# A change to a kernel

A Trainium2 kernel in raw Bass. Each change is traced through the code before it is run; then its result is given, and at the end why.

## The inputs

From the reference program:

~~~python
kernel_name = 'mk_seq_postln_d1_jaxref_r8_5b0756'
_drawn_inputs = setup_inputs
def setup_inputs(seed: int=0):
    np.random.seed(seed)
    _w = jnp.asarray
    def _L0_attn_setup():
        import jax, jax.numpy as jnp
        import numpy as np
        import math
        D_MODEL, D_C, D_R, NH = (128, 128, 32, 16)
        HD = D_MODEL // NH
        B, T = (2, 256)
        def _rope_tables(T, d_R):
            inv_freq = 1.0 / 10000.0 ** (jnp.arange(0, d_R, 2, dtype=jnp.float32) / d_R)
            t = jnp.arange(T, dtype=jnp.float32)
            freqs = jnp.outer(t, inv_freq)
            return (jnp.cos(freqs), jnp.sin(freqs))
        def _rotary_apply(x, cos, sin):
            d = x.shape[-1]
            x1, x2 = (x[..., :d // 2], x[..., d // 2:])
            return jnp.concatenate([x1 * cos - x2 * sin, x2 * cos + x1 * sin], axis=-1)
        key = jax.random.key(seed)
        ks = jax.random.split(key, 8)
        s = lambda fan_in: 1.0 / math.sqrt(fan_in)
        return {'x': jax.random.normal(ks[0], (B, T, D_MODEL), jnp.float32), 'W_kv_down': jax.random.normal(ks[1], (D_MODEL, D_C), jnp.float32) * s(D_MODEL), 'W_k_up': jax.random.normal(ks[2], (D_C, D_MODEL), jnp.float32) * s(D_C), 'W_v_up': jax.random.normal(ks[3], (D_C, D_MODEL), jnp.float32) * s(D_C), 'W_q': jax.random.normal(ks[4], (D_MODEL, D_MODEL), jnp.float32) * s(D_MODEL), 'W_q_rope': jax.random.normal(ks[5], (D_MODEL, D_R), jnp.float32) * s(D_MODEL), 'W_k_rope': jax.random.normal(ks[6], (D_C, D_R), jnp.float32) * s(D_C), 'W_o': jax.random.normal(ks[7], (D_MODEL, D_MODEL), jnp.float32) * s(D_MODEL)}
    _L0_attn_in = _L0_attn_setup()
    def _L0_ffn_setup():
        import jax, jax.numpy as jnp
        import numpy as np
        TOP_K = 2
        def _gelu(x):
            return jax.nn.gelu(x, approximate=False)
        key = jax.random.key(seed)
        ks = jax.random.split(key, 6)
        B, S, D, F, E = (2, 256, 128, 256, 8)
        sc_g = 1.0 / np.sqrt(D)
        def xav(k, shape, fan_in, fan_out):
            lim = np.sqrt(6.0 / (fan_in + fan_out))
            return jax.random.uniform(k, shape, jnp.float32, -lim, lim)
        return {'x': jax.random.normal(ks[0], (B, S, D), jnp.float32), 'Wg': xav(ks[1], (D, E), D, E), 'Wu': xav(ks[2], (E, D, F), D, F), 'Wd': xav(ks[3], (E, F, D), F, D), 'W1': xav(ks[4], (D, F), D, F), 'W2': xav(ks[5], (F, D), F, D)}
    _L0_ffn_in = _L0_ffn_setup()
    _d = {'L0_attn_x': _L0_attn_in['x'], 'L0_attn_W_kv_down': _L0_attn_in['W_kv_down'], 'L0_attn_W_k_up': _L0_attn_in['W_k_up'], 'L0_attn_W_v_up': _L0_attn_in['W_v_up'], 'L0_attn_W_q': _L0_attn_in['W_q'], 'L0_attn_W_q_rope': _L0_attn_in['W_q_rope'], 'L0_attn_W_k_rope': _L0_attn_in['W_k_rope'], 'L0_attn_W_o': _L0_attn_in['W_o'], 'L0_ffn_Wg': _L0_ffn_in['Wg'], 'L0_ffn_Wu': _L0_ffn_in['Wu'], 'L0_ffn_Wd': _L0_ffn_in['Wd'], 'L0_ffn_W1': _L0_ffn_in['W1'], 'L0_ffn_W2': _L0_ffn_in['W2']}
    _x0 = _d['L0_attn_x']
    _d['L0_attn_x'] = jax.random.normal(jax.random.fold_in(jax.random.key(seed), 1), (32, 256, 128), dtype=_x0.dtype)
    del _x0
    return _d
def setup_inputs(seed=0):
    import zlib
    import numpy as np
    out = dict(_drawn_inputs(seed))
    spreads = {}
    factors = {}
    for name, (base, spread) in spreads.items():
        noise = np.random.default_rng([zlib.crc32(name.encode()), seed]).standard_normal(out[name].shape)
        drawn = base * np.exp(spread * noise) if base else spread * noise
        out[name] = jnp.asarray(drawn.astype(out[name].dtype))
    for name, factor in factors.items():
        out[name] = (out[name] * factor).astype(out[name].dtype)
    return out
~~~

## The kernel

This version passes the check below. Parts that the changes do not touch are left out, as marked.

~~~python
from contextlib import ExitStack
import numpy as np
import concourse.bass as bass
from concourse import mybir
ALU = mybir.AluOpType
ACT = mybir.ActivationFunctionType
F32 = mybir.dt.float32
F16 = mybir.dt.float16
BF16 = mybir.dt.bfloat16
U32 = mybir.dt.uint32
AX_X = mybir.AxisListType.X
P = 128
NB, T, D = 32, 256, 128
NT = T // P
NH, HD, DR = 16, 8, 32
NE, F = 8, 256
NF = F // P
NX = NE + 1
EPS = 1e-5
SCORE_SCALE = 1.0 / float(np.sqrt(HD + DR))
X_SCALE, W_SCALE = 16.0, 64.0
UNSCALE = 1.0 / (X_SCALE * W_SCALE)
ROPE_ROWS = 3 * DR
QK_ROWS = ROPE_ROWS + 3 * HD
STACK_ROWS = QK_ROWS + 2
QUADS = [[3 * j + i for j in range(4)] for i in range(3)] + [[12 + j for j in range(4)]]
SUMCOL = HD
P_RING = 6
HI, LO = 0, 1
HID_RING = 3
N_GROUPS = 12
N_AV = 8
NEG = -1e30
MAX_GROUPS = [(0, 4 * g, 4) for g in range(4)] + [(1, 2 * g, 2) for g in range(8)]
LOOP_FROM, LOOP_TO = 6, 30
STAGE = {
    "transpose_x": 2, "down_project": 2, "project_qk": 1, "project_rope": 1, "project_v": 1,
    "max_group": 1, "transpose_max": 1, "score_group": 0, "values_step": 0, "transpose_av": -1,
    "transpose_attn": -1, "project_out": -1, "transpose_x1": -1, "router": -1, "up": -2, "down": -3,
    "copy_xT": 2, "copy_ckv": 2, "copy_hi_qk": 1, "exp_group": 0, "copy_av": 0, "copy_attnT": -1,
    "copy_hi_x1": -1, "gap_exponential": -2, "gelu": -2,
    "split_x": 2, "split_ckv": 2, "split_attnT": -1, "split_qk": 1, "rotate": 1, "place_values": 1, "reduce_max": 1,
    "split_max": 1, "normalise": -1, "residual1": -1, "norm1": -1, "split_x1": -1, "route": -1,
    "make_gates": -2, "add_expert": -3, "moments2": -3, "norm2": -3,
    "mask_group": 0, "split_hidden": -2, "deviation1": -1, "deviation2": -3,
    "load_x": 2, "stack_heads": 1, "stack_rope": 1, "stack_max": 1, "load_residual": -1, "store": -3,
}
PE_ORDER = [
    ("down", 0), ("down", 1), ("project_qk", 0), ("score_group", 0), ("score_group", 1), ("down", 2),
    ("down", 3), ("project_rope", 0), ("score_group", 2), ("score_group", 3), ("values_step", 0), ("down", 4),
    ("score_group", 4), ("score_group", 5), ("values_step", 1), ("down", 5), ("down", 6), ("transpose_av", 0),
    ("score_group", 6), ("score_group", 7), ("values_step", 2), ("down", 7), ("project_v", 0),
    ("score_group", 8), ("score_group", 9), ("values_step", 3), ("down", 8), ("transpose_attn", 0),
    ("score_group", 10), ("score_group", 11), ("values_step", 4), ("values_step", 5), ("up", 0), ("up", 1),
    ("transpose_x", 0), ("max_group", 0), ("max_group", 1), ("values_step", 6), ("values_step", 7), ("up", 2),
    ("project_out", 0), ("max_group", 2), ("max_group", 3), ("up", 3), ("up", 4), ("down_project", 0),
    ("max_group", 4), ("max_group", 5), ("max_group", 6), ("up", 5), ("transpose_x1", 0), ("max_group", 7),
    ("max_group", 8), ("max_group", 9), ("up", 6), ("up", 7), ("router", 0), ("max_group", 10),
    ("max_group", 11), ("up", 8), ("transpose_max", 0),
]
ACT_ORDER = [
    ("gap_exponential", 0), ("copy_hi_qk", 0), ("exp_group", 0), ("exp_group", 1), ("exp_group", 2),
    ("exp_group", 3), ("exp_group", 4), ("exp_group", 5), ("exp_group", 6), ("exp_group", 7), ("exp_group", 8),
    ("exp_group", 9), ("copy_attnT", 0), ("exp_group", 10), ("exp_group", 11), ("copy_xT", 0), ("gelu", 0),
    ("gelu", 1), ("copy_av", 0), ("gelu", 2), ("copy_ckv", 0), ("gelu", 3), ("gelu", 4), ("copy_hi_x1", 0),
    ("gelu", 5), ("gelu", 6), ("gelu", 7), ("gelu", 8),
]
DVE_ORDER = [
    ("make_gates", 0), ("add_expert", 0), ("split_qk", 0), ("add_expert", 1), ("add_expert", 2), ("rotate", 0),
    ("add_expert", 3), ("add_expert", 4), ("add_expert", 5), ("normalise", 0), ("add_expert", 6),
    ("add_expert", 7), ("place_values", 0), ("add_expert", 8), ("split_attnT", 0), ("moments2", 0),
    ("reduce_max", 0), ("reduce_max", 1), ("split_x", 0), ("residual1", 0), ("norm2", 0), ("reduce_max", 2),
    ("reduce_max", 3), ("reduce_max", 4), ("reduce_max", 5), ("reduce_max", 6), ("norm1", 0), ("split_ckv", 0),
    ("split_x1", 0), ("reduce_max", 7), ("reduce_max", 8), ("reduce_max", 9), ("route", 0), ("reduce_max", 10),
    ("reduce_max", 11), ("split_max", 0),
]
POOL_ORDER = [
    ("mask_group", 0), ("mask_group", 1), ("mask_group", 2), ("mask_group", 3), ("mask_group", 4),
    ("mask_group", 5), ("mask_group", 6), ("mask_group", 7), ("mask_group", 8), ("mask_group", 9),
    ("mask_group", 10), ("mask_group", 11), ("deviation2", 0), ("split_hidden", 0), ("split_hidden", 1),
    ("split_hidden", 2), ("deviation1", 0), ("split_hidden", 3), ("split_hidden", 4), ("split_hidden", 5),
    ("split_hidden", 6), ("split_hidden", 7), ("split_hidden", 8),
]
SP_ORDER = [
    ("load_x", 0), ("load_residual", 0), ("stack_heads", 0), ("stack_rope", 0), ("store", 0), ("stack_max", 0),
]
class Batch:
    def __init__(self, index, pair, parity):
        self.index, self.pair, self.parity = index, pair, parity
        self.exists = not isinstance(index, int) or 0 <= index < NB
    def count(self, per_batch, j=0):
        return self.index * per_batch + j
    def before(self, k):
        return Batch(self.index - k, None, (self.parity + k) % 2)
def walk(engine, iteration):
    def plain(i):
        def at(offset):
            n = i + offset
            return Batch(n, n // 2, n % 2)
        iteration(at)
    def looped(k, half):
        def at(offset):
            n = half + offset
            return Batch(2 * k + n, k + n // 2, n % 2)
        iteration(at)
    for i in range(-2, LOOP_FROM):
        plain(i)
    with engine.Fori(LOOP_FROM // 2, LOOP_TO // 2) as k:
        looped(k, 0)
        looped(k, 1)
    for i in range(LOOP_TO, NB + 3):
        plain(i)
def run(engine, order, steps):
    def iteration(at):
        for step, j in order:
            n = at(STAGE[step])
            if n.exists:
                steps[step](n, j)
    walk(engine, iteration)
def wait(engine, semaphore, value):
    if not isinstance(value, int) or value > 0:
        engine.wait_ge(semaphore, value)
def wait_before(engine, semaphore, value, passed):
    engine.wait_ge(semaphore, value)
    engine.sem_inc(passed, 1)
def av_of_group(g):
    return g // 2 if g < 8 else g - 4
def build_layer(nc, x, w_kvd, w_ku, w_vu, w_q, w_qr, w_kr, w_o, w_g, w_u, w_d, w_1, w_2, tables, out):
    ctx = ExitStack()
    with ctx:
        def sb(name, shape, dt=F32):
            return ctx.enter_context(nc.sbuf_tensor(name, shape, dt))
        def ps(name, shape):
            return ctx.enter_context(nc.psum_tensor(name, shape, F32))
        def sem(name):
            return ctx.enter_context(nc.semaphore(name))
        def parts(name, shape):
            return sb(f"{name}_hi", shape, F16), sb(f"{name}_lo", shape, F16)
# ... lines 139 to 168 left out
        rope_sin = sb("rope_sin", [2 * DR, T])
        rope_sum = sb("rope_sum", [2 * DR, T])
        rope_hi, rope_lo = parts("roped", [2 * DR, T])
        q_st = sb("q_st", [P, 2, NH, T], F16)
        k_st = sb("k_st", [P, 2, NH, T], F16)
        v_pad = sb("v_pad", [P, 2, NT, NH, 32])
        neg_max = sb("neg_max", [P, NT, NH])
        nm_hi = sb("nm_hi", [NH, T], F16)
        nm_lo = sb("nm_lo", [NH, T], F16)
        probs = sb("probs", [P, P_RING, 512])
        av_sb = sb("av_sb", [P, 2, T])
        sum_inv = sb("sum_inv", [P, NT, NH])
        attn = sb("attn", [P, NT, D])
        attnT = parts("attnT", [P, T])
        xres = sb("xres", [P, 2, NT, D])
        res1 = sb("res1", [P, NT, D])
        stats1 = sb("stats1", [P, NT, 6])
        mv1 = sb("mv1", [P, NT, 2])
        ve1 = sb("ve1", [P, NT])
# ... lines 188 to 193 left out
        gap = sb("gap", [P, 2, NT])
        gap_exp = sb("gap_exp", [P, NT])
        top_no = sb("top_no", [P, NT, 8])
        gate_den = sb("gate_den", [P, NT])
        gate1 = sb("gate1", [P, NT])
        gate2 = sb("gate2", [P, NT])
        pick1 = sb("pick1", [P, NT, NE])
        pick2 = sb("pick2", [P, NT, NE])
        gates = sb("gates", [P, 2, NT, NE])
        hid_full = sb("hid_full", [P, HID_RING, NF * T])
        hid = parts("hid", [P, NX, NF * T])
        acc = sb("acc", [P, NT, D])
        stats2 = sb("stats2", [P, NT, 6])
        mv2 = sb("mv2", [P, NT, 2])
        ve2 = sb("ve2", [P, NT])
        rstd2 = sb("rstd2", [P, NT])
        yout = sb("yout", [P, 2, NT, D])
        ring = ps("ring", [P, 3, 512])
        mbank = ps("mbank", [P, 2, 512])
# ... lines 213 to 232 left out
        pe_av = sem("pe_av")
# ... lines 234 to 250 left out
        pool_hid = sem("pool_hid")
# ... lines 252 to 270 left out
        CONSTS, WEIGHTS = 8, 28
        N_ROPE, N_V, N_NORM, N_LN, N_ROUTE, N_GATE = 5, 3, 5, 7, 6, 9
        N_SUM = 1 + NE * NT
        x_tiles = x.rearrange("b (t p) d -> b p t d", p=P)
        out_tiles = out.rearrange("b (t p) d -> b p t d", p=P)
        def dram_batch(ap, batch):
            return ap[bass.ds(batch.index, 1)].rearrange("b p t d -> (b p) t d")
# ... lines 278 to 285 left out
        ALL_WEIGHTS = 16 * len(weight_loads)
        block = ctx.enter_context(nc.Block())
        @block.sync
        def _(sp):
            for to, source in weight_loads:
                sp.dma_start(to, source).then_inc(ld_w, 16)
            def load_x(n, _):
                wait(sp, pe_xT, n.count(1, -1))
                sp.dma_start(xin[:, n.parity], dram_batch(x_tiles, n)).then_inc(ld_x[n.parity], 16)
            def load_residual(n, _):
                wait(sp, dve_ln1, n.count(N_LN, 1 - 2 * N_LN))
                sp.dma_start(xres[:, n.parity], dram_batch(x_tiles, n)).then_inc(ld_r[n.parity], 16)
            def stack_heads(n, _):
                wait(sp, pe_score, n.count(N_GROUPS, -N_GROUPS))
                wait(sp, act_qk_hi, n.count(1, 1))
                wait(sp, dve_qk_lo, n.count(1, 1))
                for j, (q_part, k_part) in enumerate([(HI, HI), (HI, LO), (LO, HI)]):
                    rows = slice(ROPE_ROWS + j * HD, ROPE_ROWS + (j + 1) * HD)
                    sp.dma_start(q_st[rows, n.parity], qk[q_part][:, 0, :]).then_inc(st_qk, 16)
                    sp.dma_start(k_st[rows, n.parity], qk[k_part][:, 1, :]).then_inc(st_qk, 16)
            def stack_rope(n, _):
                wait(sp, dve_rope, n.count(N_ROPE, N_ROPE))
                for j, (q_part, k_part) in enumerate([(rope_hi, rope_hi), (rope_hi, rope_lo), (rope_lo, rope_hi)]):
                    for stack, part, at_row in [(q_st, q_part, 0), (k_st, k_part, DR)]:
                        src = part[at_row:at_row + DR, :].unsqueeze(1).to_broadcast([DR, NH, T])
                        sp.dma_start(stack[j * DR:(j + 1) * DR, n.parity], src).then_inc(st_rope, 16)
            def stack_max(n, _):
                wait(sp, dve_nm, n.count(2, 2))
                for j, part in enumerate([nm_hi, nm_lo]):
                    row = slice(QK_ROWS + j, QK_ROWS + j + 1)
                    sp.dma_start(q_st[row, n.parity], part[:, :]).then_inc(st_max, 16)
            def store(n, _):
                wait(sp, dve_ln2, n.count(N_LN - 1, N_LN - 1))
                sp.dma_start(dram_batch(out_tiles, n), yout[:, n.parity]).then_inc(st_out[n.parity], 16)
# ... lines 320 to 324 left out
            for parity in range(2):
                sp.wait_ge(st_out[parity], 16 * NB // 2)
        @block.tensor
        def _(pe):
            def transpose_x(n):
                pe.wait_ge(ld_x[n.parity], n.pair * 16 + 16)
                for t in range(NT):
                    mm = pe.transpose(xbank[:, t * P:(t + 1) * P], xin[:, n.parity, t, :], ident[:, :])
                mm.then_inc(pe_xT, 1)
            def three(to, stationary, moving, start=True, stop=True, place=None):
                terms = [(HI, HI), (HI, LO), (LO, HI)]
                for j, (a, b) in enumerate(terms):
                    mm = pe.matmul(to, stationary[a][...], moving[b][...], start=start and j == 0, stop=stop and j == 2,
                                   tile_position=place)
                return mm
            def down_project(n):
                pe.wait_ge(dve_x_lo, n.count(1, 1))
                three(xbank[:, 0:T], wkvd, [part[:, n.parity, :] for part in xT]).then_inc(pe_ckv, 1)
            def project_qk(n):
                pe.wait_ge(dve_ckv_lo, n.count(1, 1))
                three(xbank[:, 0:T], [w[:, :, :].rearrange("p d h -> p (d h)") for w in wq],
                      [part[:, n.parity, :] for part in xT])
                three(xbank[:, T:2 * T], [w[:, :, :].rearrange("p d h -> p (d h)") for w in wk],
                      [part[:, n.parity, :] for part in ckvT]).then_inc(pe_qk, 1)
            def project_rope(n):
                for swapped in range(2):
                    for j, (a, b) in enumerate([(HI, HI), (HI, LO), (LO, HI)]):
                        for strip, (w, of) in enumerate([(wqr, xT), (wkr, ckvT)]):
                            mm = pe.matmul(xbank[DR * strip:DR * (strip + 1), swapped * T:(swapped + 1) * T],
                                           w[a][:, swapped, :], of[b][:, n.parity, :], start=(j == 0),
                                           stop=(j == 2), tile_position=(0, DR * strip), skip_group_check=True)
                mm.then_inc(pe_rope, 1)
            def project_v(n):
                for t in range(NT):
                    mm = three(xbank[:, t * P:(t + 1) * P], [part[:, n.parity, t * P:(t + 1) * P] for part in ckvT], wv)
                mm.then_inc(pe_v, 1)
            def max_group(n, g):
                if g == 0:
                    pe.wait_ge(st_qk, n.count(96, 96))
                    pe.wait_ge(st_rope, n.count(96, 96))
                wait(pe, dve_max, n.count(N_GROUPS, g - 1))
                t, h0, nh = MAX_GROUPS[g]
                keys = (t + 1) * P
# ... lines 368 to 375 left out
            def transpose_max(n):
                pe.wait_ge(dve_max, n.count(N_GROUPS, N_GROUPS))
                for t in range(NT):
                    mm = pe.transpose(xbank[0:NH, t * P:(t + 1) * P], neg_max[:, t, :], ident[:, :])
                mm.then_inc(pe_nmT, 1)
            def score_group(n, g):
                if g == 0:
                    pe.wait_ge(st_max, n.count(32, 32))
                    pe.wait_ge(dve_v, n.count(N_V, N_V))
                if g >= 3:
                    pe.wait_ge(act_exp, n.count(N_GROUPS, g - 2))
                elif n.before(3).exists:
                    pe.wait_ge(act_gelu, n.before(3).count(NX, NX - 2 + g))
                else:
                    wait(pe, act_exp, n.count(N_GROUPS, g - 2))
                if g < 8:
                    heads, kt = QUADS[g // 2][2 * (g % 2):2 * (g % 2) + 2], 0
# ... lines 393 to 400 left out
            def values_step(n, s):
                groups = [2 * s, 2 * s + 1] if s < 4 else [s + 4]
                pe.wait_ge(pool_mask, n.count(N_GROUPS, groups[-1] + 1))
                if s == 0:
                    wait(pe, act_av, n.count(1, 0))
                kt, quad = s // 4, s % 4
                part, cols = quad // 3, slice(kt * P, T)
                for j, h in enumerate(QUADS[quad]):
                    if kt == 0:
                        p_cols = probs[:, groups[j // 2] % P_RING, (j % 2) * T:(j % 2 + 1) * T]
                    else:
                        p_cols = probs[:, groups[0] % P_RING, j * P:(j + 1) * P]
                    mm = pe.matmul(avbank[32 * j:32 * j + 32, part, cols], v_pad[:, n.parity, kt, h, :], p_cols,
                                   start=(s == 0), stop=(s == N_AV - 1), skip_group_check=True,
                                   tile_position=(0, 32 * j))
                mm.then_inc(pe_av, 1)
            def transpose_av(n):
                pe.wait_ge(act_av, n.count(1, 1))
                for part in range(2):
                    for t in range(NT):
                        mm = pe.transpose(xbank[:, (part * NT + t) * P:(part * NT + t + 1) * P],
                                          av_sb[:, part, t * P:(t + 1) * P], ident[:, :])
                mm.then_inc(pe_avT, 1)
            def transpose_attn(n):
                pe.wait_ge(dve_norm, n.count(N_NORM, N_NORM))
                for t in range(NT):
                    mm = pe.transpose(xbank[:, t * P:(t + 1) * P], attn[:, t, :], ident[:, :])
                mm.then_inc(pe_attnT, 1)
            def project_out(n):
                pe.wait_ge(dve_attnT_lo, n.count(1, 1))
                for t in range(NT):
                    mm = three(xbank[:, t * P:(t + 1) * P], [part[:, t * P:(t + 1) * P] for part in attnT], wo)
                mm.then_inc(pe_o, 1)
            def transpose_x1(n):
                pe.wait_ge(dve_ln1, n.count(N_LN, N_LN))
                for t in range(NT):
                    mm = pe.transpose(xbank[:, t * P:(t + 1) * P], x1[:, n.parity, t, :], ident[:, :])
                mm.then_inc(pe_x1T, 1)
            def router(n):
                pe.wait_ge(dve_x1_lo, n.count(1, 1))
                for t in range(NT):
                    mm = three(xbank[:, t * NE:(t + 1) * NE], [part[:, n.parity, t * P:(t + 1) * P] for part in x1T], wg)
                mm.then_inc(pe_logit, 1)
            def up(n, e):
                if e >= 3:
                    pe.wait_ge(act_gelu, n.count(NX, e - 2))
                elif n.before(-2).exists:
                    pe.wait_ge(act_exp, n.before(-2).count(N_GROUPS, N_GROUPS - 2 + e))
                else:
                    wait(pe, act_gelu, n.count(NX, e - 2))
                for c in range(NF):
                    mm = three(ring[:, e % 3, c * T:(c + 1) * T], [w[:, e, c * P:(c + 1) * P] for w in wu],
                               [part[:, n.parity, :] for part in x1T])
                mm.then_inc(pe_up, 1)
            def down(n, e):
                pe.wait_ge(pool_hid, n.count(NX, e + 1))
                if e == 0:
                    wait(pe, dve_sum, n.count(N_SUM, 0))
                else:
                    pe.wait_ge(dve_sum, n.count(N_SUM, 1 + NT * (e - 1)))
                for t in range(NT):
                    for c in range(NF):
                        at_token = c * T + t * P
                        mm = three(ybank[:, t * D:(t + 1) * D], [part[:, e, at_token:at_token + P] for part in hid],
                                   [w[:, e, c, :] for w in wd], start=(c == 0), stop=(c == NF - 1))
                mm.then_inc(pe_down, 1)
            readers = {
                "transpose_x": (dve_x_lo, 1, 1), "down_project": (dve_ckv_lo, 1, 1), "project_qk": (dve_qk_lo, 1, 1),
                "project_rope": (dve_rope, N_ROPE, 2),
                "project_v": (dve_v, N_V, N_V), "transpose_av": (dve_norm, N_NORM, N_NORM),
                "transpose_attn": (dve_attnT_lo, 1, 1), "project_out": (dve_ln1, N_LN, 1),
                "transpose_x1": (dve_x1_lo, 1, 1), "router": (dve_route, N_ROUTE, 1), "transpose_max": (dve_nm, 2, 2),
            }
            sharing = [step for step, _ in PE_ORDER if step in readers]
            def small(step, product):
                at_place = sharing.index(step)
                def taken(n, j):
                    for back in range(1, 4 * len(sharing)):
                        other = sharing[(at_place - back) % len(sharing)]
                        laps = (back - at_place + len(sharing) - 1) // len(sharing)
                        before = n.before(STAGE[step] - STAGE[other] + laps)
                        if before.exists:
                            semaphore, per_batch, count = readers[other]
                            wait(pe, semaphore, before.count(per_batch, count))
                            break
                    product(n)
                return taken
            pe.wait_ge(consts_made, CONSTS)
            pe.wait_ge(weights_made, WEIGHTS)
            pe.wait_ge(ld_w, ALL_WEIGHTS)
# ... lines 491 to 506 left out
        def _(act):
            def copy_hi_qk(n, _):
                pe_done = n.count(1, 1)
                act.wait_ge(pe_qk, pe_done)
                wait(act, st_qk, n.count(96, 0))
                act.mul(qk[HI][:, :, :].rearrange("p a t -> p (a t)"), xbank[:, :], 1.0 / W_SCALE
                        ).then_inc(act_qk_hi, 1)
            def gap_exponential(n, _):
                act.wait_ge(dve_route, n.count(N_ROUTE, N_ROUTE))
                wait(act, dve_gate, n.count(N_GATE, 0))
                act.activation(gap_exp[:, :], gap[:, n.parity, :], ACT.Exp, scale=UNSCALE).then_inc(act_gap, 1)
            def exp_group(n, g):
                act.wait_ge(pe_score, n.count(N_GROUPS, g + 1))
                if g >= P_RING:
                    act.wait_ge(pe_av, n.count(N_AV, av_of_group(g - P_RING) + 1))
                else:
                    wait(act, pe_av, n.count(N_AV, av_of_group(g + P_RING) + 1 - N_AV))
                act.activation(probs[:, g % P_RING, :], ring[:, g % 3, :], ACT.Exp, scale=SCORE_SCALE
                               ).then_inc(act_exp, 1)
            def copy_av(n, _):
                act.wait_ge(pe_av, n.count(N_AV, N_AV))
                wait(act, pe_avT, n.count(1, 0))
                act.copy(av_sb[:, :, :], avbank[:, :, :]).then_inc(act_av, 1)
            def copy_attnT(n, _):
                act.wait_ge(pe_attnT, n.count(1, 1))
                wait(act, pe_o, n.count(1, 0))
                act.copy(attnT[HI][:, :], xbank[:, 0:T]).then_inc(act_attnT, 1)
            def copy_xT(n, _):
                act.wait_ge(pe_xT, n.count(1, 1))
                wait(act, pe_qk, n.count(1, -1))
                wait(act, pe_rope, n.count(1, -1))
                act.copy(xT[HI][:, n.parity, :], xbank[:, 0:T]).then_inc(act_xT, 1)
            def copy_ckv(n, _):
                act.wait_ge(pe_ckv, n.count(1, 1))
                wait(act, pe_qk, n.count(1, -1))
                wait(act, pe_rope, n.count(1, -1))
                wait(act, pe_v, n.count(1, -1))
                act.mul(ckvT[HI][:, n.parity, :], xbank[:, 0:T], 1.0 / W_SCALE).then_inc(act_ckv, 1)
            def copy_hi_x1(n, _):
                act.wait_ge(pe_x1T, n.count(1, 1))
                wait(act, pe_up, n.count(NX, -NX))
                act.mul(x1T[HI][:, n.parity, :], xbank[:, 0:T], X_SCALE).then_inc(act_x1_hi, 1)
            def gelu(n, e):
                act.wait_ge(pe_up, n.count(NX, e + 1))
                wait(act, pe_down, n.count(NX, e + 1 - NX))
                act.activation(hid[HI][:, e, :], ring[:, e % 3, :], ACT.Gelu, scale=UNSCALE)
                wait(act, pool_hid, n.count(NX, e + 1 - HID_RING))
                act.activation(hid_full[:, e % HID_RING, :], ring[:, e % 3, :], ACT.Gelu, scale=UNSCALE
                               ).then_inc(act_gelu, 1)
            run(act, ACT_ORDER, {
                "copy_xT": copy_xT, "copy_ckv": copy_ckv, "copy_hi_qk": copy_hi_qk, "exp_group": exp_group,
                "copy_av": copy_av, "copy_attnT": copy_attnT, "copy_hi_x1": copy_hi_x1,
                "gap_exponential": gap_exponential, "gelu": gelu,
            })
        @block.gpsimd
        def _(pool):
            pool.memset(q_st[:, :, :, :], 0.0).then_inc(consts_made, 1)
            pool.wait_ge(consts_made, 1)
            pool.memset(k_st[96:P, :, :, :], 1.0).then_inc(consts_made, 1)
            pool.wait_ge(consts_made, 2)
            pool.memset(ident[:, :], 0.0).then_inc(consts_made, 1)
            pool.wait_ge(consts_made, 3)
            pool.affine_select(out=ident[:, :], in_=ident[:, :], compare_op=ALU.not_equal, fill=1.0, base=0,
                               pattern=[[-1, P]], channel_multiplier=1).then_inc(consts_made, 1)
            pool.wait_ge(consts_made, 4)
            pool.memset(causal[:, :, :], 0.0).then_inc(consts_made, 1)
            pool.wait_ge(consts_made, 5)
            pool.affine_select(out=causal[:, :, :], in_=causal[:, :, :], compare_op=ALU.is_ge, fill=NEG, base=0,
                               pattern=[[0, 4], [-1, P]], channel_multiplier=1).then_inc(consts_made, 1)
            pool.wait_ge(consts_made, 6)
            pool.memset(minus_half[:, :], -0.5).then_inc(consts_made, 1)
            pool.wait_ge(consts_made, 7)
            pool.iota(expert_int[:, :], pattern=[[1, NE]], base=0, channel_multiplier=0).then_inc(consts_made, 1)
            pool.wait_ge(consts_made, CONSTS)
            def mask_group(n, g):
                wait_before(pool, act_exp, n.count(N_GROUPS, g + 1), pool_passed)
                heads = 2 if g < 8 else 4
                block_of = probs[:, g % P_RING, :].rearrange("p (a q) -> p a q", a=heads)[:, :, 0:P]
                pool.affine_select(out=block_of, in_=block_of, compare_op=ALU.is_ge, fill=0.0, base=0,
                                   pattern=[[0, heads], [1, P]], channel_multiplier=-1).then_inc(pool_mask, 1)
            def split_hidden(n, e):
                pool.wait_ge(act_gelu, n.count(NX, e + 1))
                wait(pool, pe_down, n.count(NX, e + 1 - NX))
                pool.tensor_tensor(hid[LO][:, e, :], hid_full[:, e % HID_RING, :], hid[HI][:, e, :], ALU.subtract
                                   ).then_inc(pool_hid, 1)
            def inverse_deviation(n, made, mv, ve, rstd, done):
                wait_before(pool, made[0], made[1], pool_passed)
                pool.tensor_scalar(ve[:, :], mv[:, :, 1], EPS, None, ALU.add).then_inc(done, 1)
                pool.wait_ge(done, n.count(2, 1))
                pool.tensor_tensor(rstd[:, :], ve[:, :], minus_half[:, :], ALU.pow).then_inc(done, 1)
            def deviation1(n, _):
                inverse_deviation(n, (dve_ln1, n.count(N_LN, 5)), mv1, ve1, rstd1, pool_rstd1)
            def deviation2(n, _):
                inverse_deviation(n, (dve_ln2, n.count(N_LN - 1, 4)), mv2, ve2, rstd2, pool_rstd2)
            run(pool, POOL_ORDER, {"mask_group": mask_group, "split_hidden": split_hidden, "deviation1": deviation1, "deviation2": deviation2})
        @block.vector
        def _(dve):
# ... lines 604 to 624 left out
            for w_in, (hi, lo) in splits:
                dve.tensor_scalar(hi[...], w_in[...], W_SCALE, None, ALU.mult).then_inc(weights_made, 1)
            dve.wait_ge(weights_made, 6 + len(splits))
            for w_in, (hi, lo) in splits:
                dve.scalar_tensor_tensor(lo[...], w_in[...], W_SCALE, hi[...], ALU.mult, ALU.subtract
# ... lines 630 to 633 left out
            dve.wait_ge(weights_made, WEIGHTS)
            def low_part(lo, hi, of, scale, done):
                dve.scalar_tensor_tensor(lo, of, scale, hi, ALU.mult, ALU.subtract).then_inc(done, 1)
            def split_x(n, _):
                dve.wait_ge(act_xT, n.count(1, 1))
                low_part(xT[LO][:, n.parity, :], xT[HI][:, n.parity, :], xbank[:, 0:T], 1.0, dve_x_lo)
            def split_ckv(n, _):
                dve.wait_ge(act_ckv, n.count(1, 1))
                low_part(ckvT[LO][:, n.parity, :], ckvT[HI][:, n.parity, :], xbank[:, 0:T], 1.0 / W_SCALE, dve_ckv_lo)
            def split_attnT(n, _):
                dve.wait_ge(act_attnT, n.count(1, 1))
                low_part(attnT[LO][:, :], attnT[HI][:, :], xbank[:, 0:T], 1.0, dve_attnT_lo)
            def split_qk(n, _):
                dve.wait_ge(act_qk_hi, n.count(1, 1))
                wait(dve, st_qk, n.count(96, 0))
                low_part(qk[LO][:, :, :].rearrange("p a t -> p (a t)"), qk[HI][:, :, :].rearrange("p a t -> p (a t)"),
                         xbank[:, :], 1.0 / W_SCALE, dve_qk_lo)
            def rotate(n, _):
                dve.wait_ge(pe_rope, n.count(1, 1))
                rows = slice(0, 2 * DR)
                dve.tensor_tensor(rope_cos[:, :], xbank[rows, 0:T], rope[:, 0, :], ALU.mult).then_inc(dve_rope, 1)
                dve.tensor_tensor(rope_sin[:, :], xbank[rows, T:2 * T], rope[:, 1, :], ALU.mult).then_inc(dve_rope, 1)
                dve.wait_ge(dve_rope, n.count(N_ROPE, 2))
                dve.tensor_tensor(rope_sum[:, :], rope_cos[:, :], rope_sin[:, :], ALU.add).then_inc(dve_rope, 1)
                dve.wait_ge(dve_rope, n.count(N_ROPE, 3))
                wait(dve, st_rope, n.count(96, 0))
                dve.tensor_copy(rope_hi[:, :], rope_sum[:, :]).then_inc(dve_rope, 1)
                dve.wait_ge(dve_rope, n.count(N_ROPE, 4))
                low_part(rope_lo[:, :], rope_hi[:, :], rope_sum[:, :], 1.0, dve_rope)
            def place_values(n, _):
                dve.wait_ge(pe_v, n.count(1, 1))
                wait(dve, pe_av, n.count(N_AV, -N_AV))
                for t in range(NT):
                    to = v_pad[:, n.parity, t, :, :].rearrange("p h c -> p (h c)")
                    v = xbank[:, t * P:(t + 1) * P]
                    dst = bass.AP(to.tensor, to.offset, [list(to.ap[0]), [96, 4], [41, 3], [1, HD]])
                    dve.tensor_scalar(dst, v[:, 0:12 * HD].rearrange("p (j i d) -> p j i d", j=4, i=3),
                                      1.0 / W_SCALE, None, ALU.mult).then_inc(dve_v, 1)
                v = xbank[:, 0:NT * P].rearrange("p (t h d) -> p t h d", t=NT, d=HD)
                dve.tensor_scalar(v_pad[:, n.parity, :, 12:NH, 0:HD], v[:, :, 12:NH, :], 1.0 / W_SCALE, None,
                                  ALU.mult).then_inc(dve_v, 1)
            def normalise(n, _):
                dve.wait_ge(pe_avT, n.count(1, 1))
                a = xbank[:, 0:NT * P].rearrange("p (t j c) -> p t j c", t=NT, j=4)
# ... lines 678 to 691 left out
            def moments(n, of, stats, mv, done, per_batch, first):
                dve.wait_ge(done, n.count(per_batch, first))
                for t in range(NT):
                    dve.bn_stats(stats[:, t, :], of[:, t, :]).then_inc(done, 1)
                wait_before(dve, done, n.count(per_batch, first + NT), dve_passed)
                for t in range(NT):
                    dve.bn_aggr(mv[:, t, :], stats[:, t, :]).then_inc(done, 1)
            def scaled(n, of, mv, rstd, to, made, done):
                dve.wait_ge(made, n.count(2, 2))
                for t in range(NT):
                    dve.tensor_scalar(to[:, n.parity, t, :], of[:, t, :], mv[:, t, 0:1], rstd[:, t:t + 1],
                                      ALU.subtract, ALU.mult).then_inc(done, 1)
            def residual1(n, _):
                dve.wait_ge(pe_o, n.count(1, 1))
                dve.wait_ge(ld_r[n.parity], n.pair * 16 + 16)
                dve.scalar_tensor_tensor(res1[:, :, :].rearrange("p t d -> p (t d)"), xbank[:, 0:T], 1.0 / W_SCALE,
                                         xres[:, n.parity, :, :].rearrange("p t d -> p (t d)"),
                                         ALU.mult, ALU.add).then_inc(dve_ln1, 1)
                moments(n, res1, stats1, mv1, dve_ln1, N_LN, 1)
            def norm1(n, _):
                scaled(n, res1, mv1, rstd1, x1, pool_rstd1, dve_ln1)
            def split_x1(n, _):
                dve.wait_ge(act_x1_hi, n.count(1, 1))
                low_part(x1T[LO][:, n.parity, :], x1T[HI][:, n.parity, :], xbank[:, 0:T], X_SCALE, dve_x1_lo)
# ... lines 716 to 744 left out
            def reduce_max(n, g):
                dve.wait_ge(pe_max, n.count(N_GROUPS, g + 1))
                if g == 0:
                    wait(dve, pe_nmT, n.count(1, 0))
                t, h0, nh = MAX_GROUPS[g]
                dve.tensor_reduce(neg_max[:, t, h0:h0 + nh], mbank[:, g % 2, :].rearrange("p (h k) -> p h k", h=nh),
                                  AX_X, ALU.max, negate=True).then_inc(dve_max, 1)
            def split_max(n, _):
                dve.wait_ge(pe_nmT, n.count(1, 1))
                wait(dve, st_max, n.count(32, 0))
                dve.tensor_copy(nm_hi[:, :], xbank[0:NH, 0:T]).then_inc(dve_nm, 1)
                dve.wait_ge(dve_nm, n.count(2, 1))
                dve.tensor_tensor(nm_lo[:, :], xbank[0:NH, 0:T], nm_hi[:, :], ALU.subtract).then_inc(dve_nm, 1)
# ... lines 758 to 772 left out
            def moments2(n, _):
                dve.wait_ge(dve_sum, n.count(N_SUM, N_SUM))
                for t in range(NT):
                    dve.bn_stats(stats2[:, t, :], acc[:, t, :]).then_inc(dve_ln2, 1)
                wait_before(dve, dve_ln2, n.count(N_LN - 1, NT), dve_passed)
                for t in range(NT):
                    dve.bn_aggr(mv2[:, t, :], stats2[:, t, :]).then_inc(dve_ln2, 1)
            def norm2(n, _):
                wait(dve, st_out[n.parity], n.pair * 16)
                scaled(n, acc, mv2, rstd2, yout, pool_rstd2, dve_ln2)
# ... lines 783 to 789 left out
_INS = ["L0_attn_x", "L0_attn_W_kv_down", "L0_attn_W_k_up", "L0_attn_W_v_up", "L0_attn_W_q", "L0_attn_W_q_rope",
        "L0_attn_W_k_rope", "L0_attn_W_o", "L0_ffn_Wg", "L0_ffn_Wu", "L0_ffn_Wd", "L0_ffn_W1", "L0_ffn_W2"]
def rope_tables():
    inv_freq = (1.0 / np.float32(10000.0) ** (np.arange(0, DR, 2, dtype=np.float32) / np.float32(DR))).astype(np.float32)
    angle = np.outer(np.arange(T, dtype=np.float32), inv_freq).astype(np.float32).T
    cos = np.concatenate([np.cos(angle), np.cos(angle)])
    sin = np.concatenate([-np.sin(angle), np.sin(angle)])
    both = np.stack([np.tile(cos, (2, 1)), np.tile(sin, (2, 1))], axis=1) / W_SCALE
    return np.ascontiguousarray(both.astype(np.float32))
def kernel(**inputs):
    import concourse.bacc as bacc
    from concourse.bass_utils import run_bass_kernel_spmd
    nc = bacc.Bacc("TRN2", target_bir_lowering=False, num_devices=1)
    arrays = {f"in_{name}": np.ascontiguousarray(inputs[name]) for name in _INS}
    arrays["rope_tables"] = rope_tables()
    args = [nc.dram_tensor(name, a.shape, mybir.dt.from_np(a.dtype), kind="ExternalInput").ap()
            for name, a in arrays.items()]
    out = nc.dram_tensor("out", (NB, T, D), F32, kind="ExternalOutput").ap()
    build_layer(nc, *args, out)
    r = run_bass_kernel_spmd(nc, [arrays], core_ids=[0])
    return r.results[0]["out"]
~~~

## The check

Each version is built for the chip and then run in the instruction-level simulator with its race detector on. The run must end, and the outputs must be finite and agree with the reference within bounds. A version can fail by a data race, a semaphore race, a deadlock, NaN or inf, wrong values, a read of memory that it has not written, or a refusal by the build. The simulator fills memory that was never written with NaN and refuses most reads of bytes that still belong to an earlier tile.

## Change 1, to the kernel above

~~~diff
--- before.py
+++ after.py
@@ -25,64 +25,57 @@
 STACK_ROWS = QK_ROWS + 2
 QUADS = [[3 * j + i for j in range(4)] for i in range(3)] + [[12 + j for j in range(4)]]
 SUMCOL = HD
-P_RING = 6
 HI, LO = 0, 1
-HID_RING = 3
 N_GROUPS = 12
 N_AV = 8
 NEG = -1e30
 MAX_GROUPS = [(0, 4 * g, 4) for g in range(4)] + [(1, 2 * g, 2) for g in range(8)]
 LOOP_FROM, LOOP_TO = 6, 30
-STAGE = {
-    "transpose_x": 2, "down_project": 2, "project_qk": 1, "project_rope": 1, "project_v": 1,
-    "max_group": 1, "transpose_max": 1, "score_group": 0, "values_step": 0, "transpose_av": -1,
-    "transpose_attn": -1, "project_out": -1, "transpose_x1": -1, "router": -1, "up": -2, "down": -3,
-    "copy_xT": 2, "copy_ckv": 2, "copy_hi_qk": 1, "exp_group": 0, "copy_av": 0, "copy_attnT": -1,
-    "copy_hi_x1": -1, "gap_exponential": -2, "gelu": -2,
-    "split_x": 2, "split_ckv": 2, "split_attnT": -1, "split_qk": 1, "rotate": 1, "place_values": 1, "reduce_max": 1,
-    "split_max": 1, "normalise": -1, "residual1": -1, "norm1": -1, "split_x1": -1, "route": -1,
-    "make_gates": -2, "add_expert": -3, "moments2": -3, "norm2": -3,
-    "mask_group": 0, "split_hidden": -2, "deviation1": -1, "deviation2": -3,
-    "load_x": 2, "stack_heads": 1, "stack_rope": 1, "stack_max": 1, "load_residual": -1, "store": -3,
-}
 PE_ORDER = [
-    ("down", 0), ("down", 1), ("project_qk", 0), ("score_group", 0), ("score_group", 1), ("down", 2),
-    ("down", 3), ("project_rope", 0), ("score_group", 2), ("score_group", 3), ("values_step", 0), ("down", 4),
-    ("score_group", 4), ("score_group", 5), ("values_step", 1), ("down", 5), ("down", 6), ("transpose_av", 0),
-    ("score_group", 6), ("score_group", 7), ("values_step", 2), ("down", 7), ("project_v", 0),
-    ("score_group", 8), ("score_group", 9), ("values_step", 3), ("down", 8), ("transpose_attn", 0),
-    ("score_group", 10), ("score_group", 11), ("values_step", 4), ("values_step", 5), ("up", 0), ("up", 1),
-    ("transpose_x", 0), ("max_group", 0), ("max_group", 1), ("values_step", 6), ("values_step", 7), ("up", 2),
-    ("project_out", 0), ("max_group", 2), ("max_group", 3), ("up", 3), ("up", 4), ("down_project", 0),
-    ("max_group", 4), ("max_group", 5), ("max_group", 6), ("up", 5), ("transpose_x1", 0), ("max_group", 7),
-    ("max_group", 8), ("max_group", 9), ("up", 6), ("up", 7), ("router", 0), ("max_group", 10),
-    ("max_group", 11), ("up", 8), ("transpose_max", 0),
+    ("down", 0, -3), ("down", 1, -3), ("project_qk", 0, 1), ("score_group", 0, 0), ("score_group", 1, 0),
+    ("down", 2, -3), ("down", 3, -3), ("project_rope", 0, 1), ("score_group", 2, 0), ("score_group", 3, 0),
+    ("values_step", 0, 0), ("down", 4, -3), ("score_group", 4, 0), ("score_group", 5, 0), ("values_step", 1, 0),
+    ("down", 5, -3), ("down", 6, -3), ("transpose_av", 0, -1), ("score_group", 6, 0), ("score_group", 7, 0),
+    ("values_step", 2, 0), ("down", 7, -3), ("project_v", 0, 1), ("score_group", 8, 0), ("score_group", 9, 0),
+    ("values_step", 3, 0), ("down", 8, -3), ("transpose_attn", 0, -1), ("score_group", 10, 0),
+    ("score_group", 11, 0), ("values_step", 4, 0), ("values_step", 5, 0), ("up", 0, -2), ("up", 1, -2),
+    ("transpose_x", 0, 2), ("max_group", 0, 1), ("max_group", 1, 1), ("values_step", 6, 0),
+    ("values_step", 7, 0), ("up", 2, -2), ("project_out", 0, -1), ("max_group", 2, 1), ("max_group", 3, 1),
+    ("up", 3, -2), ("up", 4, -2), ("down_project", 0, 2), ("max_group", 4, 1), ("max_group", 5, 1),
+    ("max_group", 6, 1), ("up", 5, -2), ("transpose_x1", 0, -1), ("max_group", 7, 1), ("max_group", 8, 1),
+    ("max_group", 9, 1), ("up", 6, -2), ("up", 7, -2), ("router", 0, -1), ("max_group", 10, 1),
+    ("max_group", 11, 1), ("up", 8, -2), ("transpose_max", 0, 1),
 ]
 ACT_ORDER = [
-    ("gap_exponential", 0), ("copy_hi_qk", 0), ("exp_group", 0), ("exp_group", 1), ("exp_group", 2),
-    ("exp_group", 3), ("exp_group", 4), ("exp_group", 5), ("exp_group", 6), ("exp_group", 7), ("exp_group", 8),
-    ("exp_group", 9), ("copy_attnT", 0), ("exp_group", 10), ("exp_group", 11), ("copy_xT", 0), ("gelu", 0),
-    ("gelu", 1), ("copy_av", 0), ("gelu", 2), ("copy_ckv", 0), ("gelu", 3), ("gelu", 4), ("copy_hi_x1", 0),
-    ("gelu", 5), ("gelu", 6), ("gelu", 7), ("gelu", 8),
+    ("gap_exponential", 0, -2), ("copy_hi_qk", 0, 1), ("exp_group", 0, 0), ("exp_group", 1, 0),
+    ("exp_group", 2, 0), ("exp_group", 3, 0), ("exp_group", 4, 0), ("exp_group", 5, 0), ("exp_group", 6, 0),
+    ("exp_group", 7, 0), ("exp_group", 8, 0), ("exp_group", 9, 0), ("copy_attnT", 0, -1), ("exp_group", 10, 0),
+    ("exp_group", 11, 0), ("copy_xT", 0, 2), ("gelu", 0, -2), ("gelu", 1, -2), ("copy_av", 0, 0),
+    ("gelu", 2, -2), ("copy_ckv", 0, 2), ("gelu", 3, -2), ("gelu", 4, -2), ("copy_hi_x1", 0, -1),
+    ("gelu", 5, -2), ("gelu", 6, -2), ("gelu", 7, -2), ("gelu", 8, -2),
 ]
 DVE_ORDER = [
-    ("make_gates", 0), ("add_expert", 0), ("split_qk", 0), ("add_expert", 1), ("add_expert", 2), ("rotate", 0),
-    ("add_expert", 3), ("add_expert", 4), ("add_expert", 5), ("normalise", 0), ("add_expert", 6),
-    ("add_expert", 7), ("place_values", 0), ("add_expert", 8), ("split_attnT", 0), ("moments2", 0),
-    ("reduce_max", 0), ("reduce_max", 1), ("split_x", 0), ("residual1", 0), ("norm2", 0), ("reduce_max", 2),
-    ("reduce_max", 3), ("reduce_max", 4), ("reduce_max", 5), ("reduce_max", 6), ("norm1", 0), ("split_ckv", 0),
-    ("split_x1", 0), ("reduce_max", 7), ("reduce_max", 8), ("reduce_max", 9), ("route", 0), ("reduce_max", 10),
-    ("reduce_max", 11), ("split_max", 0),
+    ("make_gates", 0, -2), ("add_expert", 0, -3), ("split_qk", 0, 1), ("add_expert", 1, -3),
+    ("add_expert", 2, -3), ("rotate", 0, 1), ("add_expert", 3, -3), ("add_expert", 4, -3),
+    ("add_expert", 5, -3), ("normalise", 0, -1), ("add_expert", 6, -3), ("add_expert", 7, -3),
+    ("place_values", 0, 1), ("add_expert", 8, -3), ("split_attnT", 0, -1), ("moments2", 0, -3),
+    ("reduce_max", 0, 1), ("reduce_max", 1, 1), ("split_x", 0, 2), ("residual1", 0, -1), ("norm2", 0, -3),
+    ("reduce_max", 2, 1), ("reduce_max", 3, 1), ("reduce_max", 4, 1), ("reduce_max", 5, 1),
+    ("reduce_max", 6, 1), ("norm1", 0, -1), ("split_ckv", 0, 2), ("split_x1", 0, -1), ("reduce_max", 7, 1),
+    ("reduce_max", 8, 1), ("reduce_max", 9, 1), ("route", 0, -1), ("reduce_max", 10, 1), ("reduce_max", 11, 1),
+    ("split_max", 0, 1),
 ]
 POOL_ORDER = [
-    ("mask_group", 0), ("mask_group", 1), ("mask_group", 2), ("mask_group", 3), ("mask_group", 4),
-    ("mask_group", 5), ("mask_group", 6), ("mask_group", 7), ("mask_group", 8), ("mask_group", 9),
-    ("mask_group", 10), ("mask_group", 11), ("deviation2", 0), ("split_hidden", 0), ("split_hidden", 1),
-    ("split_hidden", 2), ("deviation1", 0), ("split_hidden", 3), ("split_hidden", 4), ("split_hidden", 5),
-    ("split_hidden", 6), ("split_hidden", 7), ("split_hidden", 8),
+    ("mask_group", 0, 0), ("mask_group", 1, 0), ("mask_group", 2, 0), ("mask_group", 3, 0),
+    ("mask_group", 4, 0), ("mask_group", 5, 0), ("mask_group", 6, 0), ("mask_group", 7, 0),
+    ("mask_group", 8, 0), ("mask_group", 9, 0), ("mask_group", 10, 0), ("mask_group", 11, 0),
+    ("deviation2", 0, -3), ("split_hidden", 0, -2), ("split_hidden", 1, -2), ("split_hidden", 2, -2),
+    ("deviation1", 0, -1), ("split_hidden", 3, -2), ("split_hidden", 4, -2), ("split_hidden", 5, -2),
+    ("split_hidden", 6, -2), ("split_hidden", 7, -2), ("split_hidden", 8, -2),
 ]
 SP_ORDER = [
-    ("load_x", 0), ("load_residual", 0), ("stack_heads", 0), ("stack_rope", 0), ("store", 0), ("stack_max", 0),
+    ("load_x", 0, 2), ("load_residual", 0, -1), ("stack_heads", 0, 1), ("stack_rope", 0, 1), ("store", 0, -3),
+    ("stack_max", 0, 1),
 ]
 class Batch:
     def __init__(self, index, pair, parity):
@@ -108,12 +101,12 @@
     with engine.Fori(LOOP_FROM // 2, LOOP_TO // 2) as k:
         looped(k, 0)
         looped(k, 1)
-    for i in range(LOOP_TO, NB + 3):
+    for i in range(LOOP_TO, NB + 4):
         plain(i)
 def run(engine, order, steps):
     def iteration(at):
-        for step, j in order:
-            n = at(STAGE[step])
+        for step, j, ahead in order:
+            n = at(ahead)
             if n.exists:
                 steps[step](n, j)
     walk(engine, iteration)
@@ -175,7 +168,7 @@
         neg_max = sb("neg_max", [P, NT, NH])
         nm_hi = sb("nm_hi", [NH, T], F16)
         nm_lo = sb("nm_lo", [NH, T], F16)
-        probs = sb("probs", [P, P_RING, 512])
+        probs = sb("probs", [P, N_GROUPS, 512])
         av_sb = sb("av_sb", [P, 2, T])
         sum_inv = sb("sum_inv", [P, NT, NH])
         attn = sb("attn", [P, NT, D])
@@ -200,7 +193,7 @@
         pick1 = sb("pick1", [P, NT, NE])
         pick2 = sb("pick2", [P, NT, NE])
         gates = sb("gates", [P, 2, NT, NE])
-        hid_full = sb("hid_full", [P, HID_RING, NF * T])
+        hid_full = sb("hid_full", [P, NX, NF * T])
         hid = parts("hid", [P, NX, NF * T])
         acc = sb("acc", [P, NT, D])
         stats2 = sb("stats2", [P, NT, 6])
@@ -407,9 +400,9 @@
                 part, cols = quad // 3, slice(kt * P, T)
                 for j, h in enumerate(QUADS[quad]):
                     if kt == 0:
-                        p_cols = probs[:, groups[j // 2] % P_RING, (j % 2) * T:(j % 2 + 1) * T]
+                        p_cols = probs[:, groups[j // 2], (j % 2) * T:(j % 2 + 1) * T]
                     else:
-                        p_cols = probs[:, groups[0] % P_RING, j * P:(j + 1) * P]
+                        p_cols = probs[:, groups[0], j * P:(j + 1) * P]
                     mm = pe.matmul(avbank[32 * j:32 * j + 32, part, cols], v_pad[:, n.parity, kt, h, :], p_cols,
                                    start=(s == 0), stop=(s == N_AV - 1), skip_group_check=True,
                                    tile_position=(0, 32 * j))
@@ -471,14 +464,14 @@
                 "transpose_attn": (dve_attnT_lo, 1, 1), "project_out": (dve_ln1, N_LN, 1),
                 "transpose_x1": (dve_x1_lo, 1, 1), "router": (dve_route, N_ROUTE, 1), "transpose_max": (dve_nm, 2, 2),
             }
-            sharing = [step for step, _ in PE_ORDER if step in readers]
+            sharing = [(step, ahead) for step, _, ahead in PE_ORDER if step in readers]
             def small(step, product):
-                at_place = sharing.index(step)
+                at_place = [other for other, _ in sharing].index(step)
                 def taken(n, j):
                     for back in range(1, 4 * len(sharing)):
-                        other = sharing[(at_place - back) % len(sharing)]
+                        other, ahead = sharing[(at_place - back) % len(sharing)]
                         laps = (back - at_place + len(sharing) - 1) // len(sharing)
-                        before = n.before(STAGE[step] - STAGE[other] + laps)
+                        before = n.before(sharing[at_place][1] - ahead + laps)
                         if before.exists:
                             semaphore, per_batch, count = readers[other]
                             wait(pe, semaphore, before.count(per_batch, count))
@@ -517,11 +510,8 @@
                 act.activation(gap_exp[:, :], gap[:, n.parity, :], ACT.Exp, scale=UNSCALE).then_inc(act_gap, 1)
             def exp_group(n, g):
                 act.wait_ge(pe_score, n.count(N_GROUPS, g + 1))
-                if g >= P_RING:
-                    act.wait_ge(pe_av, n.count(N_AV, av_of_group(g - P_RING) + 1))
-                else:
-                    wait(act, pe_av, n.count(N_AV, av_of_group(g + P_RING) + 1 - N_AV))
-                act.activation(probs[:, g % P_RING, :], ring[:, g % 3, :], ACT.Exp, scale=SCORE_SCALE
+                wait(act, pe_av, n.count(N_AV, av_of_group(g) + 1 - N_AV))
+                act.activation(probs[:, g, :], ring[:, g % 3, :], ACT.Exp, scale=SCORE_SCALE
                                ).then_inc(act_exp, 1)
             def copy_av(n, _):
                 act.wait_ge(pe_av, n.count(N_AV, N_AV))
@@ -550,8 +540,8 @@
                 act.wait_ge(pe_up, n.count(NX, e + 1))
                 wait(act, pe_down, n.count(NX, e + 1 - NX))
                 act.activation(hid[HI][:, e, :], ring[:, e % 3, :], ACT.Gelu, scale=UNSCALE)
-                wait(act, pool_hid, n.count(NX, e + 1 - HID_RING))
-                act.activation(hid_full[:, e % HID_RING, :], ring[:, e % 3, :], ACT.Gelu, scale=UNSCALE
+                wait(act, pool_hid, n.count(NX, e + 1 - NX))
+                act.activation(hid_full[:, e, :], ring[:, e % 3, :], ACT.Gelu, scale=UNSCALE
                                ).then_inc(act_gelu, 1)
             run(act, ACT_ORDER, {
                 "copy_xT": copy_xT, "copy_ckv": copy_ckv, "copy_hi_qk": copy_hi_qk, "exp_group": exp_group,
@@ -581,13 +571,13 @@
             def mask_group(n, g):
                 wait_before(pool, act_exp, n.count(N_GROUPS, g + 1), pool_passed)
                 heads = 2 if g < 8 else 4
-                block_of = probs[:, g % P_RING, :].rearrange("p (a q) -> p a q", a=heads)[:, :, 0:P]
+                block_of = probs[:, g, :].rearrange("p (a q) -> p a q", a=heads)[:, :, 0:P]
                 pool.affine_select(out=block_of, in_=block_of, compare_op=ALU.is_ge, fill=0.0, base=0,
                                    pattern=[[0, heads], [1, P]], channel_multiplier=-1).then_inc(pool_mask, 1)
             def split_hidden(n, e):
                 pool.wait_ge(act_gelu, n.count(NX, e + 1))
                 wait(pool, pe_down, n.count(NX, e + 1 - NX))
-                pool.tensor_tensor(hid[LO][:, e, :], hid_full[:, e % HID_RING, :], hid[HI][:, e, :], ALU.subtract
+                pool.tensor_tensor(hid[LO][:, e, :], hid_full[:, e, :], hid[HI][:, e, :], ALU.subtract
                                    ).then_inc(pool_hid, 1)
             def inverse_deviation(n, made, mv, ve, rstd, done):
                 wait_before(pool, made[0], made[1], pool_passed)
~~~

### Trace

1. The hunks in order.
   - Constants: `P_RING`, `HID_RING` and `STAGE` go. Each order tuple gains a third field, the batch offset.
   - `walk`: the plain tail becomes `range(LOOP_TO, NB + 4)`. `run`: unpacks `step, j, ahead`.
   - `probs`: [128, 6, 512] becomes [128, 12, 512] F32. `hid_full`: [128, 3, 512] becomes [128, 9, 512] F32.
   - `values_step`, `exp_group`, `mask_group`: slot index becomes `g` itself. `exp_group` has one `pe_av` wait.
   - `small`/`sharing`: offsets come from the tuples (shared bank `xbank`).
   - `gelu`, `split_hidden`: slot becomes `e`. The `pool_hid` wait becomes `e + 1 - NX`.

2. Order tuples. Does any offset differ from the old `STAGE`?
   - PE: `down` -3, `project_qk`/`project_rope`/`project_v` 1, `score_group` and `values_step` 0, `transpose_av`, `transpose_attn`, `project_out`, `transpose_x1`, `router` -1, `up` -2, `transpose_x` and `down_project` 2, `max_group` and `transpose_max` 1. All equal the old table, and the sequence from `("down", 0, -3)` to `("transpose_max", 0, 1)` is unchanged.
   - ACT: `gap_exponential` and `gelu` -2, `copy_hi_qk` 1, `exp_group` and `copy_av` 0, `copy_attnT` and `copy_hi_x1` -1, `copy_xT` and `copy_ckv` 2. Equal.
   - DVE: `make_gates` -2, `add_expert`, `moments2`, `norm2` -3, `split_qk`, `rotate`, `place_values`, `reduce_max`, `split_max` 1, `normalise`, `split_attnT`, `residual1`, `norm1`, `split_x1`, `route` -1, `split_x` and `split_ckv` 2. Equal.
   - Pool: `mask_group` 0, `deviation2` -3, `split_hidden` -2, `deviation1` -1. SP: 2, -1, 1, 1, -3, 1. Equal.

3. Tail of `walk`. Trip i = 34 runs offset -3 on batch 31, the last `down` and `store`. The new trip i = 35 gives batch 32 at offset -3 and 33 to 37 elsewhere. `self.exists` tests `0 <= index < NB`, so 32 fails and no instruction is emitted. The final `sp.wait_ge(st_out[parity], 16 * NB // 2)` asks 256, met by 16 stores per parity. The extra trip is empty.

4. `small`. Is the predecessor still the same? `sharing` keeps the 11 steps that are in `readers`, in PE order: `project_qk` at place 0, then `project_rope`, `transpose_av`, and so on to `transpose_max` at place 10.
   - For `project_rope` (place 1), back 1: other is `project_qk`, laps = (1 - 1 + 10) // 11 = 0, shift 1 - 1 + 0 = 0, so the wait is `dve_qk_lo` of the same batch.
   - For `project_qk` (place 0), back 1: other is `transpose_max`, laps = (1 - 0 + 10) // 11 = 1, shift 1 - 1 + 1 = 1, so the wait is `dve_nm` of the preceding batch, count 2.
   - For `transpose_av`, back 1: other is `project_rope`, shift -1 - 1 + 0 = -2, the batch two later, which is the one that trip handled.
   `sharing[at_place][1]` plays the part of `STAGE[step]` and the unpacked `ahead` that of `STAGE[other]`. `[other for other, _ in sharing].index(step)` yields an integer. The waits are identical to the old ones.

5. `probs`: reuse of a slot. Batch n group g writes `probs[:, g, :]`; the last accesses to it are by batch n - 1, `mask_group` and then `values_step`. The write waits on `n.count(N_AV, av_of_group(g) + 1 - N_AV)`.
   - n = 0: the values run from -7 (g = 0) to 0 (g = 11), and `wait` skips them. Nothing has touched the slots.
   - n = 1, g = 0: 8 + 0 + 1 - 8 = 1, the end of `values_step` 0 of batch 0, whose groups are [0, 1]. g = 7: 4, step 3, groups [6, 7]. g = 8: 5, step 4, group [8]. g = 11: 8, step 7.
   - n = 17: g = 5 asks 136 + 3 - 8 = 131 = 16·8 + 3, step 2 of batch 16.
   - n = 31: g = 11 asks 248, all of batch 30.
   The PE increments `pe_av` on the last matmul of the step; the Trainium skill's TensorE page states that matmuls start and complete in program order, so the count covers all four heads.
   The mask of batch n - 1 is ordered too, because that step first waited `pool_mask`.

6. `probs`: reading. Could the PE read an unmasked or unwritten slot? Step s < 4 reads `groups[j // 2]`, i.e. 2s and 2s + 1, with columns `(j % 2) * T`, up to 512. Step s >= 4 reads slot s + 4 (8 to 11), with columns `j * P`. The step waits `pool_mask` for `groups[-1] + 1`; at n = 0, s = 3 that is 8, and `mask_group` itself waited `act_exp` for g + 1. The exp writes the entire 512-wide slot, so nothing unwritten is read. The largest index is 11 of 12.

7. Were the removed within-batch `pe_av` waits guarding something besides the ring? The exp also reads `ring[:, g % 3, :]`, protected by `pe_score` before it and by the PE's `act_exp` or `act_gelu` wait before overwriting. `avbank` is written by the PE and read by `copy_av`, which carries its own `pe_av` wait for all eight steps; step 0 of the next batch waits `act_av`. `v_pad` is guarded by `place_values` with `n.count(N_AV, -N_AV)`: batch 2 asks 8, so batch 0 has finished with that parity. None leaned on the removed wait. The body of `score_group` is partly left out; its waits are printed.

8. `hid_full`. Batch n, expert e writes slot e after `pool_hid >= 9(n - 1) + e + 1`.
   - n = 0: values -8 to 0, skipped; the slots are fresh.
   - n = 1: e = 0 asks 1, e = 8 asks 9: the `split_hidden` of batch 0 that read the same slot.
   - n = 31: e = 4 asks 284 - 0 = 30·9 + 5 = 275; the first figure, 284, is 31·9 + 5 before subtracting 9, and 275 is the wait.
   `split_hidden` reads slot e after `act_gelu` e + 1, and its `hid[HI]` operand comes from the activation in front, on the same engine. Can the missing increment on that first GELU matter now? The increment belongs to the second activation; the PSUM page describes the ScalarE queue as strict FIFO, but that alone is not a completion claim. In the passing version at n = 0, e = 0 to 2, the `pool_hid` wait was likewise skipped, and elsewhere it concerned an earlier expert's split, so it never ordered these two activations or stood in for an increment.

9. `hid` and the gelu ring. `hid[HI][:, e]` is overwritten after `pe_down` reaches 9(n - 1) + e + 1, and `hid[LO]` has the same wait. `up` for e >= 3 waits `act_gelu` e - 2, and that increment follows both reads of `ring[:, e % 3]`. `score_group` 0 to 2 waits the `act_gelu` of `n.before(3)`, counts 7, 8, 9, the batch whose `up` ran in the preceding trip. The PSUM slots remain ordered.

10. Deadlock. ACT in trip i waits for `pe_av` of batch i - 1, issued by the PE in trip i - 1, and for `pool_hid` of the preceding gelu batch, issued by Pool in the preceding trip. Both are older than the within-trip waits they replace, so no cycle appears.

11. Space. Growth is 12,288 bytes for `probs` and 12,288 for `hid_full`. The printed buffers sum to about 117 KB per partition. The others are unseen, but sizes taken from their uses (F32 expert weights and F16 halves about 37 KB, attention weights about 6 KB, the rest about 18 KB) bring it near 179 KB. The SBUF page gives about 208 KiB usable, so roughly 30 KB stays free. The exact total cannot be formed.

12. Operands. Engines, dtypes and shapes are as before; only the middle index differs. The removed names could survive only in left-out lines, none of which the diff altered, and the printed uses of all three are replaced.

13. Weighing. No ordering, index or offset fault was found. The riskiest new access is the exp write of `probs[:, g, :]` over the preceding batch's slot, closed by `wait(act, pe_av, n.count(N_AV, av_of_group(g) + 1 - N_AV))`. The residual risk is the unseen part of the SBUF total. The forecast is a pass.

Verdict before the run: it passes the check (chance of passing: 94 in 100).

### Result

The version passed the check.

## Why change 1 passed

A near version deadlocked:

~~~text
DeadlockException: Deadlock detected!
simulate(): machine quiescent with 44 timeline(s) still parked — deadlock:
  core 0 I-104: parked on SemWait { wait: SyncWait { sync_type: semaphore, id: 155, ant_name: Some("dve_nm"), wait_mode: sem_ge_imm, wait_value: Some(4), wait_reg: None }, receive_overhead_ns: 0 }
  core 0 I-4732: parked on SemWait { wait: SyncWait { sync_type: semaphore, id: 120, ant_name: Some("pe_av"), wait_mode: sem_ge_imm, wait_value: Some(1), wait_reg: None }, receive_overhead_ns: 8 }
[cut]
~~~

From that version to this one (the hunks that bear on the fault; 6 others are left out):

~~~diff
--- before.py
+++ after.py
@@ -26,7 +26,5 @@
 QUADS = [[3 * j + i for j in range(4)] for i in range(3)] + [[12 + j for j in range(4)]]
 SUMCOL = HD
-P_RING = 12
 HI, LO = 0, 1
-HID_RING = NX
 N_GROUPS = 12
 N_AV = 8
@@ -513,9 +511,6 @@
             def exp_group(n, g):
                 act.wait_ge(pe_score, n.count(N_GROUPS, g + 1))
-                if g >= P_RING:
-                    act.wait_ge(pe_av, n.count(N_AV, av_of_group(g - P_RING) + 1))
-                else:
-                    wait(act, pe_av, n.count(N_AV, av_of_group(g + P_RING) + 1 - N_AV))
-                act.activation(probs[:, g % P_RING, :], ring[:, g % 3, :], ACT.Exp, scale=SCORE_SCALE
+                wait(act, pe_av, n.count(N_AV, av_of_group(g) + 1 - N_AV))
+                act.activation(probs[:, g, :], ring[:, g % 3, :], ACT.Exp, scale=SCORE_SCALE
                                ).then_inc(act_exp, 1)
             def copy_av(n, _):
~~~

The place most exposed is the reuse of `probs[:, g, :]`: with twelve slots the last earlier user of slot g is group g of the preceding batch. `wait(act, pe_av, n.count(N_AV, av_of_group(g) + 1 - N_AV))` names that user. For batch 0 it gives -7 at g = 0 and 0 at g = 11, so `wait` emits nothing; for batch 1 it gives 1 and 8.

The near version kept `av_of_group(g + P_RING) + 1 - N_AV` with `P_RING = 12`. For batch 0, g = 0 that is `av_of_group(12)` = 12 - 4 = 8, so 8 + 1 - 8 = 1. The ACT queue would then need `pe_av >= 1` before the first exp. But `pe_av` first rises at `values_step` 0, which needs `pool_mask` 2, and `mask_group` needs `act_exp`, which only the exp raises. That is a cycle. The message agrees: I-4732 is parked on `pe_av` at 1. The `dve_nm` wait at 4 (batch 1, 1·2 + 2) is likely downstream.

`av_of_group` names a real step for g from 0 to 11 only; adding a ring of 12 leaves that range without wrapping into the next batch. This rule comes from the code. The `HID_RING` to `NX` edits leave the same slots and the same wait.

On a chip. No chip run of this version is shown, and a pass in the simulator leaves that open.

The trace in hindsight. Step 5 decided it: it recounts the `pe_av` wait as -7 to 0 for batch 0 and 1 to 8 for batch 1. Step 10 then found no cycle.

One false step: step 8, "e = 4 asks 284 - 0 = 30·9 + 5 = 275". The subtraction is 284 - 9; the wait of 275 on which the step ends is right. The "about 117 KB" of step 11 holds: the buffers shown total 117,512 bytes, with `hid` 18,432, `probs` 24,576, `hid_full` 18,432, `q_st` and `k_st` 16,384 each, and `v_pad` 8,192 in two parities of two tiles of 16 heads, i.e. 2·2·16·32·4.

The sizes step 11 gave unseen buffers were a guess. The pass settles that the space suffices in the build and that no unseen line used a removed name. Step 7 and step 9 rested partly on `score_group`, partly left out.

To carry over. When a ring grows to hold every item of a batch, recompute the slot-free wait for batch 0: a helper such as `av_of_group` fed an index past its range can ask for a count that only the waiting instruction's own output can bring.
